# A change to a kernel

A Trainium2 kernel in raw Bass. Each change is traced through the code before it is run; then its result is given, and at the end why.

## The inputs

The reference program's inputs, by name, type and shape:

~~~text
L0_attn_x: float32 [8, 512, 128]
L0_attn_Wq: float32 [128, 128]
L0_attn_Wk: float32 [128, 128]
L0_attn_Wv: float32 [128, 128]
L0_attn_Wo: float32 [128, 128]
L0_attn_bo: float32 [128]
L0_ffn_Wr: float32 [128, 32]
L0_ffn_br: float32 [32]
L0_ffn_Wg_s: float32 [128, 64]
L0_ffn_bg_s: float32 [64]
L0_ffn_Wu_s: float32 [128, 64]
L0_ffn_bu_s: float32 [64]
L0_ffn_Wd_s: float32 [64, 128]
L0_ffn_bd_s: float32 [128]
L0_ffn_Wg: float32 [32, 128, 64]
L0_ffn_bg: float32 [32, 64]
L0_ffn_Wu: float32 [32, 128, 64]
L0_ffn_bu: float32 [32, 64]
L0_ffn_Wd: float32 [32, 64, 128]
L0_ffn_bd: float32 [32, 128]
L1_attn_w_qkv: float32 [128, 384]
L1_attn_w_out: float32 [128, 128]
L1_attn_b_out: float32 [128]
L1_attn_gamma: float32 [128]
L1_attn_beta: float32 [128]
L1_ffn_W1: float32 [8, 128, 512]
L1_ffn_b1: float32 [8, 512]
L1_ffn_W2: float32 [8, 512, 128]
L1_ffn_b2: float32 [8, 128]
L1_ffn_Wr: float32 [128, 8]
L1_ffn_br: float32 [8]
~~~

## The kernel

This version passes the check below. Parts that the changes do not touch are left out, as marked.

~~~python
from contextlib import ExitStack
import itertools
import numpy as np
import concourse.bass as bass
from concourse import mybir
ALU = mybir.AluOpType
ACT = mybir.ActivationFunctionType
AX_X = mybir.AxisListType.X
F32 = mybir.dt.float32
F32R = mybir.dt.float32r
BF16 = mybir.dt.bfloat16
U32 = mybir.dt.uint32
P = 128
D = 128
NB, S = 8, 512
NT = S // P
H, HD = 16, 8
E0, K0, I0 = 32, 8, 64
NP = E0 // 2
NPS = NP + 1
E1, I1 = 8, 512
HC = I1 // P
NJ = E1 * HC
LN_EPS = 1e-5
KERN_EPS = 1e-6
SCALE = float(HD) ** -0.5
NPART = 3
GQ = D // HD
QK_ROWS = 6 * HD
GATE0, UP0, DOWN0, WR0 = 0, NPS, 2 * NPS, 3 * NPS
NW0 = 3 * NPS + 1
WR1, UP1, DOWN1 = 0, 1, 1 + NJ
NW1 = 2 * NJ + 1
WO = 3
BG, BU, BDS, BR0, B1, B2, BR1 = 0, NPS, 2 * NPS, 2 * NPS + 1, 2 * NPS + 2, 2 * NPS + 2 + NJ, 2 * NPS + 2 + NJ + E1
NBIAS = BR1 + 1
C_ID, C_NEG, C_NEGT, C_SEL0, C_SEL1 = 0, P, 2 * P, 3 * P, 3 * P + NP * P
NCONST = C_SEL1 + E1 * P
C_OSEL = NCONST
NCONST_ALL = C_OSEL + 4 * (HD + 1)
STAGES = ("ffn0", "attn0", "ffn0", "ffn1", "attn1", "ffn1")
FIRST1 = 3
LAG = 3
NWB = 4
NGATE = 3
NU = 4
NH0, NH1 = 5, 4
NHID = 3
NW1_LOADS = 4
LOAD1 = NW1 * P // (NW1_LOADS * NB)
VC = HD + 1
QUAD = 4
NQ = H // QUAD
NBLK = S // 32
ONE = 1
ROUND = 16
DOWNS = ("down0", "down1", "down2")
TAIL = {
    ("ffn0", "ffn0"): ((0, "pe", "down0"), (1, "pe", "down1"), (2, "pe", "down2"), (2, "act", "y_out"), (4, "pe", "y_tok"), (5, "dve", "x_up")),
    ("attn0", "ffn0"): ((0, "pe", "down0"), (0, "pe", "down1"), (0, "pe", "down2"), (0, "act", "y_out"), (1, "pe", "y_tok"), (1, "dve", "x_up")),
    ("ffn1", "ffn0"): ((0, "pe", "down0"), (1, "pe", "down1"), (2, "pe", "down2"), (3, "act", "y_out"), (5, "pe", "y_tok"), (6, "dve", "x_up")),
    ("ffn1", "ffn1"): ((0, "pe", "down0"), (1, "pe", "down1"), (2, "pe", "down2"), (3, "dve", "combine"), (5, "pe", "y_tok"), (6, "dve", "x_up")),
    ("attn1", "ffn1"): ((0, "pe", "down0"), (0, "pe", "down1"), (0, "pe", "down2"), (0, "dve", "combine"), (0, "pe", "y_tok"), (0, "dve", "x_up")),
    ("attn0", "attn0"): ((1, "pe", "pv_2"), (4, "dve", "half"), (6, "dve", "fin"),
                         (16, "act", "aT_hi"), (17, "dve", "aT_lo"), (18, "pe", "proj"), (19, "dve", "res")),
    ("ffn0", "attn0"): ((0, "pe", "pv_2"), (0, "dve", "half"), (0, "dve", "fin"),
                        (7, "act", "aT_hi"), (7, "dve", "aT_lo"), (8, "pe", "proj"), (9, "dve", "res")),
    ("attn1", "attn1"): ((2, "dve", "half"), (3, "dve", "fin"), (4, "act", "aT_hi"), (5, "dve", "aT_lo"), (10, "pe", "proj"),
                         (11, "dve", "y_norm"), (12, "pool", "y_rstd"), (13, "dve", "y_scale"), (14, "pool", "y_add")),
    ("ffn1", "attn1"): ((0, "pe", "pv_last"), (0, "dve", "half"), (0, "dve", "fin"), (3, "act", "aT_hi"),
                        (3, "dve", "aT_lo"), (5, "pe", "proj"), (7, "dve", "y_norm"), (8, "pool", "y_rstd"), (10, "dve", "y_scale"), (11, "pool", "y_add")),
}
QKV_STEPS = (("pool", "keep"), ("pe", "q"), ("act", "q_hi"), ("dve", "q_lo"), ("pe", "k"), ("act", "k_hi"), ("dve", "k_lo"), ("pe", "v"), ("act", "v_out"))
NORM_STEPS = (("dve", "ln_a"), ("dve", "ln_b"), ("pool", "rstd"), ("dve", "xn_a"), ("dve", "xn_b"), ("pe", "turn"), ("act", "hi"), ("dve", "lo"))
ROUTE_STEPS = (("pe", "logits"), ("act", "lgT"), ("pe", "lg"), ("act", "aff"), ("dve", "top_a"), ("dve", "top_b"), ("dve", "top_c"),
               ("act", "exp"), ("dve", "top_d"), ("pe", "wT"), ("act", "wT_out"))
PREP = {
    "ffn0": ((0, 1, 1, 3, 4, 6, 6, 7), (8, 8, 9, 9, 10, 11, 12, 12, 13, 15, 15)),
    "ffn0 after attn0": ((4, 4, 5, 8, 8, 10, 10, 11), (12, 12, 13, 13, 13, 14, 14, 14, 15, 16, 16)),
    "attn0": ((0, 0, 0, 1, 1, 2, 2, 3), (5, 5, 6, 6, 7, 7, 7, 8, 9, 11, 11)),
    "ffn1": ((4, 5, 6, 8, 9, 12, 12, 14), (16, 16, 18, 18, 19, 20, 21, 23, 24, 27, 27)),
    "attn1": ((0, 0, 0, 1, 1, 3, 3, 4), (6, 6, 7, 7, 8, 8, 9, 9, 12, 14, 14)),
}
QKV_AT = {
    "ffn0": (None, 11, 11, 11, 12, 12, 12, 13, 14),
    "attn0": (None, 4, 4, 5, 6, 6, 7, 8, 8),
    "ffn1": (14, 17, 17, 18, 19, 19, 20, 21, 21),
    "attn1": (15, 6, 6, 6, 7, 7, 7, 8, 8),
}
LOAD_ORDER = (6, 2, 4, 0, 1, 3, 5, 7)
LOADS_FIRST = {"act": {"hi": (0,), "lgT": (1,), "wT_out": (2, 3)}, "dve": {"lo": (0,), "top_a": (1,), "end": (2, 3)}}
LOADS_LATER = {"act": {1: 4, 3: 5, 5: 6, 8: 7}, "dve": {2: 4, 4: 5, 6: 6, 9: 7}}
STAGED = 5
FIRST_PUT = {"ffn0": 16, "ffn1": 25}
W1_AT = (4, 7, 10, 13)
W1_BEFORE = (4, 8, 11, 14)
HEADS_BEFORE = (4, 6)
LAST_LOAD_BEFORE, FILL_ROWS_BEFORE = 6, 11
PC = 32
NROW = 3
PRING = 4
NS1 = NQ * NT
NF = 5
NS0 = NQ * NF
AHEAD = 8
NPAIR = 3
NP1 = 2 * NS1
PV_AT = ((-3,), (-2, -1), (), (0, 1), (2,), (3,), (4,), (5,), (6,), (7,), (), (8,), (9,), (10,), (11,), (12,))
ACT_BOTH = (0, 2, 10, 11, 13)
HALF_AT = {"attn0": 13, "attn1": 10}
PUT_AT = {"attn0": (11, 13, 18, 3), "attn1": (9, 10, 15, 2)}
Q_FILLS = ((0, ((3, 0),)), (1, ((3, 0),)), (0, ((2, 0), (0, 384))), (1, ((2, 0), (0, 384))), (None, ((1, 0),)))
K_FILLS = ((0, ((0, 0),)), (1, ((0, 0),)), (0, ((1, P), (3, 0))), (1, ((1, P), (3, 0))), (None, ((2, 0),)))
LOAD = 1024
MAX_AT = (4, 9, 14, 19)
USES = tuple(u for n in range(NS0) for u in (("q", n),) + ((("max", n),) if n in MAX_AT else ()) + (("k", n),))
AHEAD_USES = tuple((what, n - NS0) for what, n in USES if n >= NS0 - AHEAD and what != "k" and (what, n) != ("max", MAX_AT[-2]))
def max_quad(n):
    return (n + 1) // NF
def ring(use):
    what, n = use
    return (USES.index((what, n % NS0)) - (len(USES) if n < 0 else 0)) % NPAIR
class Steps:
    def __init__(self, sem, per):
        self.sem, self.per = sem, per
    def begin(self, visit):
        self.base, self.k = visit * self.per, 0
    def mark(self, ins):
        ins.then_inc(self.sem, 1)
        self.k += 1
        return self.base + self.k
    def end(self):
        assert self.k == self.per, (self.k, self.per)
SLOTS = {"ffn0": NPS, "attn0": NS0, "ffn1": NJ, "attn1": NS1}
BIAS_AT = 10
class AttnMemory:
    def __init__(self, which, alloc, part):
        def sb(name, shape, dt, stack=part):
            return alloc(name, shape, dt, stack)
        self.q_st = sb(which + "_q_st", [P, NQ, S], F32R)
        if which == "attn0":
            self.k_one = sb("k_one", [P, NQ, QUAD, S], F32R)
        else:
            self.k_st = sb(which + "_k_st", [P, NQ, S], F32R)
        self.parts = sb(which + "_parts", [P, 2, 2, S], F32R)
        self.v_tok = sb(which + "_v_tok", [P, NT, NQ, QUAD, HD], F32)
        self.v_st = sb(which + "_v_st", [P, NT, NQ, QUAD, PC], F32)
        self.attn = sb(which + "_attn", [P, NBLK, PC], F32)
        with ExitStack() as shared:
            stack = shared if which == "attn0" else part
            self.o_turn = sb(which + "_o_turn", [P, NBLK, PC], F32, stack)
            self.aT = sb(which + "_aT", [P, S], F32, stack)
        self.aT_hi, self.aT_lo = sb(which + "_aT_hi", [P, S], F32R), sb(which + "_aT_lo", [P, S], F32R)
        if which == "attn0":
            self.rmax = sb("rmax", [P, 2, NT, QUAD], F32)
def taken_by(m):
    return "act" if m % 2 == 0 or m // 2 in ACT_BOTH else "dve"
def taken(m, who):
    return sum(taken_by(i) == who for i in range(m))
def build(nc, x_in, w0, w1, wa, biases, bd3, rows, consts, out, scratch, mixed):
    nc.disable_value_cache = True
    ctx = ExitStack()
    with ctx:
        def sb(name, shape, dt, stack=ctx):
            return stack.enter_context(nc.sbuf_tensor(name, shape, dt))
        def sem(name):
            return ctx.enter_context(nc.semaphore(name))
        x = sb("x", [P, NB * NT, D], F32)
# ... lines 169 to 196 left out
        with ExitStack() as part:
            mem1 = AttnMemory("attn1", sb, part)
        w0_hi, w0_lo = sb("w0_hi", [P, NW0, P], F32R), sb("w0_lo", [P, NW0, P], F32R)
        aT_mix = mixed_sb
# ... lines 201 to 222 left out
        pair = [ctx.enter_context(nc.psum_tensor(f"pair{i}", [P, 2, S], F32)) for i in range(NPAIR)]
        bank6, bank7 = (ctx.enter_context(nc.psum_tensor(f"bank{i}", [P, S], F32)) for i in (6, 7))
        bank = [pair[i // 2][:, i % 2, :] for i in range(2 * NPAIR)] + [bank6, bank7]
# ... lines 226 to 245 left out
        u1_ready, hid1_ready, hi1a_ready, hi1v_ready, lo1p_ready, lo1v_ready, h1_used = map(sem, (
            "u1_ready", "hid1_ready", "hi1a_ready", "hi1v_ready", "lo1p_ready", "lo1v_ready", "h1_used"))
# ... lines 248 to 257 left out
        s1_ps, pv1_done = sem("s1_ps"), sem("pv1_done")
        p1_ready = {"act": sem("p1_act_ready"), "dve": sem("p1_dve_ready")}
        o_turned, eps_added, rden_ready, attn_ready = map(sem, ("o_turned", "eps_added", "rden_ready", "attn_ready"))
        aT_ready, aT_hi_ready, aT_lo_ready, o_ps = map(sem, ("aT_ready", "aT_hi_ready", "aT_lo_ready", "o_ps"))
# ... lines 262 to 279 left out
        class Chunk:
            def __init__(self, s, c):
                self.s, self.c, self.kind = s, c, STAGES[s]
                fixed = isinstance(c, int)
                self.first, self.last = fixed and c == 0, fixed and c == NB - 1
                self.very_first = self.first and s == 0
                self.causal = self.kind == "attn0"
                self.layer = 0 if self.causal else 1
                self.mem = {"attn0": mem0, "attn1": mem1}.get(self.kind)
                self.next_kind = STAGES[s + 1] if s + 1 < len(STAGES) else ""
                self.g_positive = not (self.first and STAGES[:s].count(self.kind) == 0)
            def stages_before(self, kind):
                return sum(a[:len(kind)] == kind for a in STAGES[:self.s])
            @property
            def G(self):
                return self.s * NB + self.c
            @property
            def g(self):
                return self.stages_before(self.kind) * NB + self.c
            @property
            def gf(self):
                return self.stages_before("ffn") * NB + (self.c if self.kind[:3] == "ffn" else 0)
            @property
            def ga(self):
                return self.stages_before("attn") * NB + self.c
            @property
            def parity(self):
                return self.c % 2
            @property
            def half(self):
                return 0 if self.kind[:4] == "attn" else self.parity
            def before(self):
                if self.first:
                    return Chunk(self.s - 1, NB - 1) if self.s else None
                return Chunk(self.s, self.c - 1)
            def after(self):
                if self.last:
                    return Chunk(self.s + 1, 0) if self.s + 1 < len(STAGES) else None
                return Chunk(self.s, self.c + 1)
        def settle(eng):
            if eng.engine not in passed:
                passed[eng.engine] = sem(f"passed{len(passed)}")
            eng.sem_inc(passed[eng.engine], 1)
        def products(eng, o, w_hi_, w_lo_, v_hi, v_lo, start=True, stop=True, **kw):
            eng.matmul(o, w_hi_, v_hi, start=start, stop=False, **kw)
            eng.matmul(o, w_hi_, v_lo, start=False, stop=False, **kw)
            return eng.matmul(o, w_lo_, v_hi, start=False, stop=stop, **kw)
        def reader(i, ring, n):
            if i >= ring:
                return i - ring + 1
            return max(r for r in range(n) if r % ring == i) + 1 - n
        def slot_steps(table, who, slot):
            return [step for at, engine, step in table if engine == who and at == slot]
        def prep_table(body_kind, kind, behind=""):
            norm, route = PREP[body_kind + (" after attn0" if body_kind == "ffn0" and behind == "attn0" else "")]
            steps = [(at, *step) for at, step in zip(norm, NORM_STEPS)]
            if kind[:3] == "ffn":
                return steps + [(at, *step) for at, step in zip(route, ROUTE_STEPS)]
            put = [(FIRST_PUT[body_kind], "pool", "put")] if body_kind in FIRST_PUT else []
            steps += [(at, *step) for at, step in zip(QKV_AT[body_kind], QKV_STEPS) if step[1] != "keep" or kind == "attn1"]
            return put + steps
        def run(eng, who, prep, tail_, main, between=None, begin=None):
            def body(s, c):
                ch = Chunk(s, c)
                before, after = ch.before(), ch.after()
                for slot in range(SLOTS[ch.kind]):
                    if before is not None:
                        for step in slot_steps(TAIL[ch.kind, before.kind], who, slot):
                            tail_(eng, step, before)
                    if after is not None:
                        for step in slot_steps(prep_table(ch.kind, after.kind, before.kind if before else ""), who, slot):
                            prep(eng, step, after)
                    main(eng, ch, slot)
            for _, engine, step in prep_table("ffn0", STAGES[0]):
                if engine == who:
                    for n in LOADS_FIRST.get(who, {}).get(step, ()):
                        cut_hi(eng, n) if who == "act" else cut_lo(eng, n)
                    prep(eng, step, Chunk(0, 0))
            if begin is not None:
# ... lines 359 to 370 left out
        def xs_of(ch):
            return x[:, bass.ds(ch.c * NT, NT), :]
        def gate_bank(k):
            return bank[(0, 1, 4)[k % NGATE]]
        def unit_bank(j):
            return bank[(0, 1, 2, 4)[j % NU]]
        def loaded(blocks):
            return w_lo_done, max(LOAD_ORDER.index(b * P // LOAD) for b in blocks) + 1
        def load_parts(n):
            return {(GATE0 + NP) * P // LOAD: 3, (DOWN0 + NP) * P // LOAD: 5, len(loads) - 1: 1 + QUAD}.get(LOAD_ORDER[n], 1)
        def cut_hi(eng, n):
            _, hi, _, cols = loads[n]
            eng.wait_ge(w_in[n % 4], 16 * sum(load_parts(m) for m in range(n % 4, n + 1, 4)))
            eng.activation(hi, stage_w[:, n % 4, 0:cols], ACT.Copy).then_inc(w_hi_done, 1)
        def cut_lo(eng, n):
            _, hi, lo, cols = loads[n]
            eng.wait_ge(w_hi_done, n + 1)
            eng.tensor_tensor(lo, stage_w[:, n % 4, 0:cols], hi.bitcast(F32), ALU.subtract).then_inc(w_lo_done, 1)
        def unit_of(k):
            return NP if k == 0 else k - 1
        def weight_rows(ch):
            return (hs, slice(0, E0)) if ch.kind == "ffn0" else (lgT, slice(0, E1))
        def weights_in(ch, i):
            uses = NP // NWB * 2 * ch.stages_before("ffn0") * NB + E1 // NWB * ch.stages_before("ffn1") * NB
            mine, each = (NP // NWB, 2) if ch.kind == "ffn0" else (E1 // NWB, 1)
            return wb_in[i % NWB], 16 * (uses + each * (mine * ch.c + i // NWB + 1))
        def row_of(i):
            return row[:, i, :].unsqueeze(1).broadcast_to([P, NT, D])
        def stacks_in(ch):
            return 32 * (ch.ga + 1) + 48 * (ch.g + 1 if ch.causal else NB)
        def filled(ch, use):
            what, n = use
            if what == "k":
                return p0_full, ch.g * NS0 + n + 1
            if what == "max":
                return q_full, NQ * ch.g + max_quad(n) + 1
            return s_used, ch.g * NS0 + n + AHEAD + 1
        def in_chunk(ch, use):
            return use[0] == "k" or not ch.last or use[1] < (NS0 - AHEAD if use[0] == "q" else MAX_AT[-1])
        def last_reader(ch, use):
            k = USES.index(use)
            for b in range(k - 1, -1, -1):
                if b % NPAIR == k % NPAIR and in_chunk(ch, USES[b]):
                    return filled(ch, USES[b])
            if ch.first:
                what, n = max((u for u in AHEAD_USES if ring(u) == k % NPAIR), key=AHEAD_USES.index)
                return (s_used, n + AHEAD + 1) if what == "q" else (q_full, 1)
            b = max(b for b in range(len(USES)) if b % NPAIR == k % NPAIR)
            return filled(ch.before(), USES[b])
        def pe_prep(eng, step, ch):
            w_hi_, w_lo_, blk, ne = (w0_hi, w0_lo, WR0, E0) if ch.kind == "ffn0" else (w1_hi, w1_lo, WR1, E1)
            if step == "turn":
# ... lines 423 to 430 left out
                elif not ch.very_first:
                    eng.wait_ge(wT_ready, ch.gf if ch.kind[:3] == "ffn" else ch.stages_before("ffn") * NB)
                    if not ch.first and ch.before().first and ch.s and STAGES[ch.s - 1] == "attn0":
                        eng.wait_ge(x_done, ONE + ch.G - 1)
                    if not ch.first and ch.before().first and ch.s and STAGES[ch.s - 1] == "attn1":
                        eng.wait_ge(tail.sem, 13 * (NB - 1) + 1)
                for t in range(NT):
                    ins = eng.transpose(bank7[:, t * P:(t + 1) * P], xn[:, t, :], ident[:, :])
                ins.then_inc(xnT_ps, 1)
            if step == "logits":
# ... lines 441 to 445 left out
                products(eng, bank7[:, :], w_hi_[:, blk, :], w_lo_[:, blk, :],
                         xnT_hi[:, ch.half, :], xnT_lo[:, ch.half, :]).then_inc(lgT_ps, 1)
            if step == "lg":
                eng.wait_ge(lgT_ready, ch.gf + 1)
# ... lines 450 to 453 left out
            if step == "wT":
                st = top0 if ch.kind == "ffn0" else top1
                eng.wait_ge(st.sem, ch.g * st.per + st.per)
                if ch.first and ch.s and STAGES[ch.s - 1] == "attn1":
                    eng.wait_ge(tail.sem, 13 * (NB - 2) + 1)
                for t in range(NT):
# ... lines 460 to 467 left out
            if step in ("q", "k"):
                i = "qk".index(step)
                products(eng, bank7[:, :], wa_hi[:, ch.layer, i, :], wa_lo[:, ch.layer, i, :],
                         xnT_hi[:, ch.half, :], xnT_lo[:, ch.half, :]).then_inc(proj_ps, 1)
            if step == "v":
                for t in range(NT):
                    ts = slice(t * P, (t + 1) * P)
                    ins = products(eng, bank7[:, ts], xnT_hi[:, ch.half, ts], xnT_lo[:, ch.half, ts],
                                   wa_hi[:, ch.layer, 2, :], wa_lo[:, ch.layer, 2, :])
                ins.then_inc(proj_ps, 1)
        def down0(eng, ch, p):
            eng.wait_ge(hi_ready, ch.g * NPS + p + 1)
            eng.wait_ge(lo_ready, ROUND + ch.g * NPS + p + 1)
            if p == 0 and ch.g_positive:
                eng.wait_ge(yT_ready, ch.g)
            if ch.very_first:
                eng.wait_ge(*loaded([DOWN0 + unit_of(p)]))
            ins = products(eng, bank[5][:, :], w0_hi[:, DOWN0 + unit_of(p), :], w0_lo[:, DOWN0 + unit_of(p), :],
                           h_hi[:, p % NH0, :], h_lo[:, p % NH0, :], start=(p == 0), stop=(p == NPS - 1))
            ins.then_inc(h_used, 1)
# ... lines 488 to 493 left out
            if j % HC == 0:
                eng.wait_ge(ze_ready, ROUND + ch.g * E1 + reader(e, 2, E1))
                if j == 0 and ch.s == FIRST1 and ch.first:
                    eng.wait_ge(yT_ready, ch.gf)
            ybank = bank[5 if e % 2 == 0 else 3]
            products(eng, ybank[:, :], w1_hi[:, DOWN1 + j, :], w1_lo[:, DOWN1 + j, :], h_hi[:, j % NH1, :], h_lo[:, j % NH1, :],
                     start=(j % HC == 0), stop=(j % HC == HC - 1)).then_inc(h1_used, 1)
        def pv0(eng, ch, quad, part):
            if part == 0:
                eng.wait_ge(v_put, NQ * ch.ga + quad + 1)
            if part == 0 and quad % 2 == 0 and not ch.first:
                eng.wait_ge(o_turned, 2 * ch.ga + quad // 2)
            elif part == 0 and quad == 2:
                eng.wait_ge(o_turned, 2 * ch.ga + 1)
            eng.wait_ge(p0_masked, ch.g * NS0 + quad * NF + (2, 4, 5)[part])
            for kb in ((0,), (1, 3), (2,))[part]:
                q0 = kb * P
                for j in range(QUAD):
                    fill = (j // 2, 2 + j // 2, 4)[part]
                    at = (0, P if kb == 1 else 0, 256 * (j // 2))[part]
                    ins = eng.matmul(bank6[PC * j:PC * (j + 1), q0:S], mem0.v_st[:, kb, quad, j, :],
                                     probs0[:, fill, j % 2, at:at + S - q0], start=(quad % 2 == 0 and kb == 0),
                                     stop=(quad % 2 == 1 and kb == 2), skip_group_check=True)
            ins.then_inc(pv0_done, 1)
        def taken_wait(ch, m):
            who, back = taken_by(m % NP1), 0 if m >= 0 else 1
            return p1_ready[who], ROUND + (ch.g - back) * taken(NP1, who) + taken(m % NP1 + 1, who)
        def pv1(eng, ch, n):
            quad, kb, i = n // NT, n % NT, ch.g * NS1 + n
            if kb == 0:
                eng.wait_ge(v_put, NQ * ch.ga + quad + 1)
            if n == 0 and ch.first:
                eng.wait_ge(x_done, ONE + ch.s * NB)
            if kb == 0 and quad % 2 == 0:
                eng.wait_ge(o_turned, 2 * ch.ga + quad // 2)
            for h in range(2):
                eng.wait_ge(*taken_wait(ch, 2 * n + h))
            for j in range(QUAD):
                ins = eng.matmul(bank6[PC * j:PC * (j + 1), :], mem1.v_st[:, kb, quad, j, :],
                                 probs[:, n % PRING, j, :], start=(n % 8 == 0), stop=(n % 8 == 7))
            ins.then_inc(pv1_done, 1)
        def pe_tail(eng, step, ch):
            mem = ch.mem
            if step in DOWNS:
                if ch.kind == "ffn0":
                    down0(eng, ch, NPS - LAG + DOWNS.index(step))
                else:
                    down1(eng, ch, NJ - LAG + DOWNS.index(step))
            if step == "y_tok":
                if ch.kind == "ffn0":
                    eng.wait_ge(yT_ready, ch.g + 1)
                else:
                    eng.wait_ge(acc_ready, ROUND + ch.g * E1 + E1)
                eng.wait_ge(x_done, ONE + ch.G)
                if ch.s == FIRST1 - 1 and ch.last or ch.s == FIRST1 and ch.first:
                    eng.wait_ge(b2_folded, 1)
                for t in range(NT):
                    ins = eng.transpose(bank6[:, t * P:(t + 1) * P], yT[:, t * P:(t + 1) * P], ident[:, :])
                ins.then_inc(y_tok, 1)
            if step == "pv_last":
                for m in PV_AT[0] + PV_AT[1]:
                    pv1(eng, ch, m + NS1)
            if step == "pv_2":
                pv0(eng, ch, NQ - 1, 2)
            if step == "proj":
                eng.wait_ge(aT_lo_ready, ch.ga + 1)
                if ch.kind == "attn1" and isinstance(ch.c, int) and ch.c == NB - 2:
                    eng.wait_ge(aff_ready, ch.gf + 1)
                elif ch.last or ch.causal and isinstance(ch.c, int) and ch.c == NB - 2:
                    eng.wait_ge(wT_ready, ch.gf + 1)
                    eng.wait_ge(x_done, ONE + ch.G)
                else:
                    eng.wait_ge(v_ready, ch.ga + 3)
                for t in range(NT):
                    ts = slice(t * P, (t + 1) * P)
                    ins = products(eng, bank7[:, ts], mem.aT_hi[:, ts], mem.aT_lo[:, ts],
                                   wa_hi[:, ch.layer, WO, :], wa_lo[:, ch.layer, WO, :])
                ins.then_inc(o_ps, 1)
        def pe_ffn0(eng, ch, p):
            base = ROUND + ch.g * NPS
            eng.wait_ge(hid_ready, base + reader(p, NGATE, NPS))
            if ch.very_first:
                eng.wait_ge(*loaded([GATE0 + unit_of(p), UP0 + unit_of(p)]))
            xh, xl = xnT_hi[:, ch.half, :], xnT_lo[:, ch.half, :]
            products(eng, gate_bank(p)[:, :], w0_hi[:, GATE0 + unit_of(p), :], w0_lo[:, GATE0 + unit_of(p), :], xh, xl).then_inc(g_ready, 1)
            if p:
                eng.wait_ge(prod_ready, base + reader(p, 2, NPS))
                products(eng, bank[2 + p % 2][:, :], w0_hi[:, UP0 + unit_of(p), :], w0_lo[:, UP0 + unit_of(p), :], xh, xl).then_inc(u_ready, 1)
            if p >= LAG:
                down0(eng, ch, p - LAG)
        def pe_ffn1(eng, ch, j):
            if j == 0 and ch.s == FIRST1 and ch.first:
                eng.wait_ge(w1_lo_done, ONE + NW1_LOADS * NB)
                eng.wait_ge(x_done, ONE + ch.G - 1)
                for e in range(E1):
                    shifted = range(e * HC + 1, (e + 1) * HC, 2)
                    for i, (k, w) in enumerate(itertools.product(shifted, (w1_hi, w1_lo))):
                        ins = eng.matmul(bank6[:, e:e + 1], w[:, DOWN1 + k, :].bitcast(F32), bias[:, B1 + k:B1 + k + 1],
                                         start=(i == 0), stop=(i == HC - 1))
                ins.then_inc(b2_ps, 1)
                eng.wait_ge(silu_ready, ROUND + ch.gf * NPS)
                eng.wait_ge(prod_ready, ROUND + ch.gf * NPS)
                eng.wait_ge(hid_ready, ROUND + ch.gf * NPS)
            behind = reader(j, NU, NJ) - 1
            eng.wait_ge(lo1v_ready if behind % 2 else hid1_ready, ROUND + ch.g * (NJ // 2) + behind // 2 + 1)
            products(eng, unit_bank(j)[:, :], w1_hi[:, UP1 + j, :], w1_lo[:, UP1 + j, :],
                     xnT_hi[:, ch.half, :], xnT_lo[:, ch.half, :]).then_inc(u1_ready, 1)
            if j >= LAG:
                down1(eng, ch, j - LAG)
        def heads_in(fill):
            which = Q_FILLS[fill][0]
            return range(QUAD) if which is None else (2 * which, 2 * which + 1)
        def scores_by_query(eng, ch, f, b):
            quad, fill = f // NF, f % NF
            if fill == 0:
                eng.wait_ge(st_in[quad], stacks_in(ch))
            for j in heads_in(fill):
                at0 = 256 * (j // 2) if fill == NF - 1 else 0
                for i, (qt, at) in enumerate(Q_FILLS[fill][1]):
                    w, at = (qt + 1) * P, at + at0
                    eng.matmul(pair[b][:, j % 2, at:at + w], mem0.q_st[:, quad, qt * P:(qt + 1) * P],
                               mem0.k_one[:, quad, j, 0:w], start=(i == 0 and at0 == 0), stop=True, skip_group_check=True)
            for half in range(2):
                if fill == NF - 1:
                    o = pair[b][:, half, :].rearrange("p (h s) -> p h s", h=2)[:, :, P:2 * P]
                else:
                    o = pair[b][:, half, (384, 384, 256, 256)[fill]:S]
                    if fill > 1:
                        o = o.rearrange("p (t s) -> p t s", s=P)
# ... lines 623 to 625 left out
        def scores_by_key(eng, ch, f, b):
            quad, fill = f // NF, f % NF
            if fill == 0:
                eng.wait_ge(q_full, NQ * ch.g + quad + 1)
            for j in heads_in(fill):
                at0 = 256 * (j // 2) if fill == NF - 1 else 0
                for i, (kb, at) in enumerate(K_FILLS[fill][1]):
                    w, at = S - kb * P, at + at0
                    ins = eng.matmul(pair[b][:, j % 2, at:at + w], mem0.k_one[:, quad, j, kb * P:(kb + 1) * P],
                                     mem0.q_st[:, quad, kb * P:S], start=(i == 0 and at0 == 0), stop=True, skip_group_check=True)
            ins.then_inc(st_ready, 1)
        def maxima_to_rows(eng, ch, quad, b):
            eng.wait_ge(neg_max.sem, 2 * (NQ * ch.g + quad + 1))
            eng.matmul(pair[b][:, 0, :], ident_r[:, :], mem0.q_st[:, quad, :], start=True, stop=False, skip_group_check=True)
            for t in range(NT):
                ins = eng.matmul(pair[b][:, 0, t * P:(t + 1) * P], mx[:, t, :], ident_r[:, :], start=False, stop=True, skip_group_check=True)
            ins.then_inc(q_ps, 1)
# ... lines 643 to 675 left out
        def pe_attn1(eng, ch, n):
# ... lines 677 to 681 left out
            for h in range(2):
# ... lines 683 to 689 left out
                ins.then_inc(s1_ps, 1)
            for m in PV_AT[n]:
                if m >= 0:
                    pv1(eng, ch, m)
                elif not ch.first:
                    pv1(eng, ch.before(), m + NS1)
        def act_prep(eng, step, ch):
            ne, br = (E0, BR0) if ch.kind == "ffn0" else (E1, BR1)
            if step == "hi":
                eng.wait_ge(xnT_ps, ONE + ch.G + 1)
                eng.activation(xnT_hi[:, ch.half, :], bank7[:, :], ACT.Copy).then_inc(xnT_hi_ready, 1)
            if step == "lgT":
                eng.wait_ge(lgT_ps, ch.gf + 1)
# ... lines 703 to 730 left out
        def act_tail(eng, step, ch):
            mem = ch.mem
            if step == "y_out":
                eng.wait_ge(h_used, ROUND + (ch.g + 1) * NPS)
                eng.activation(yT[:, :], bank[5][:, :], ACT.Identity, bias=bias[:, BDS:BDS + 1]).then_inc(yT_ready, 1)
            if step == "aT_hi":
                if ch.causal:
                    eng.wait_ge(mix_in, 16 * (ch.g + 1))
                    eng.wait_ge(attn_ready, 2 * ch.ga + (2 if ch.last else 3))
                else:
                    eng.wait_ge(aT_ready, ch.ga + 1)
                eng.activation(mem.aT_hi[:, :], (mixed_sb if ch.causal else mem.aT)[:, :], ACT.Copy).then_inc(aT_hi_ready, 1)
        def act_ffn0(eng, ch, p):
            def hi_part(q):
                eng.wait_ge(hid_ready, ROUND + ch.g * NPS + q + 1)
                eng.wait_ge(h_used, ROUND + ch.g * NPS + reader(q, NH0, NPS))
                eng.activation(h_hi[:, q % NH0, :], hid[:, unit_of(q) % NHID, :] if q else hs[:, :], ACT.Copy).then_inc(hi_ready, 1)
# ... lines 748 to 763 left out
        def act_ffn1(eng, ch, j):
# ... lines 765 to 767 left out
            if j % 2 == 0:
                i, half = j // 2, NJ // 2
                eng.wait_ge(u1_ready, ch.g * NJ + j + 1)
                eng.wait_ge(lo1p_ready, ROUND + ch.g * half + reader(i, NHID, half))
                eng.activation(hid[:, i % NHID, :], unit_bank(j)[:, :], ACT.Relu, bias=bias[:, B1 + j:B1 + j + 1]).then_inc(hid1_ready, 1)
                if j == 0 and ch.s == FIRST1 and ch.first:
                    eng.wait_ge(h_used, ROUND + ch.gf * NPS)
                eng.wait_ge(hid1_ready, ROUND + ch.g * half + i + 1)
                eng.wait_ge(h1_used, ROUND + ch.g * NJ + reader(j, NH1, NJ))
                eng.activation(h_hi[:, j % NH1, :], hid[:, i % NHID, :], ACT.Copy).then_inc(hi1a_ready, 1)
        def rows_to_stack(eng, ch, quad, b):
            eng.wait_ge(q_ps, NQ * ch.g + quad + 1)
            eng.activation(mem0.q_st[:, quad, :], pair[b][:, 0, :], ACT.Copy).then_inc(q_full, 1)
        def act_attn0(eng, ch, n):
            quad, fill = n // NF, n % NF
            if n == 0 and ch.first:
                rows_to_stack(eng, ch, 0, ring(("max", MAX_AT[-1] - NS0)))
                eng.wait_ge(x_done, ONE + ch.s * NB)
            if n in MAX_AT and in_chunk(ch, ("max", n)):
                rows_to_stack(eng, ch if max_quad(n) < NQ else ch.after(), max_quad(n) % NQ, ring(("max", n)))
            if quad or not ch.first:
                eng.wait_ge(pv0_done, 3 * (NQ * ch.g + quad - 1) + 1 + fill // 2)
            eng.wait_ge(st_ready, ch.g * NS0 + n + 1)
            eng.activation(probs0[:, fill, :, :], pair[ring(("k", n))][:, :, :], ACT.Exp).then_inc(p0_full, 1)
        def act_attn1(eng, ch, n):
            i = ch.g * NS1 + n
            if n == 0 and ch.first:
                eng.wait_ge(acc_ready, ROUND + ch.stages_before("ffn1") * NB * E1)
            eng.wait_ge(pv1_done, ROUND + i - PRING + 1)
            for m in (2 * n, 2 * n + 1):
                if taken_by(m) == "act":
                    eng.wait_ge(s1_ps, ch.g * NP1 + m + 1)
                    eng.activation(probs[:, n % PRING, 2 * (m % 2):2 * (m % 2) + 2, :], pair[m % NPAIR][:, :, :], ACT.Relu).then_inc(
                        p1_ready["act"], 1)
        def dve_prep(eng, step, ch):
            if step == "ln_a":
# ... lines 804 to 821 left out
            if step in ("xn_a", "xn_b"):
# ... lines 823 to 825 left out
                before = ch.before()
                if before is not None and before.kind == "attn1":
                    eng.wait_ge(kept, before.g + 1)
                for t in ((0, 1) if step == "xn_a" else (2, 3)):
# ... lines 830 to 833 left out
            if step == "lo":
                eng.wait_ge(xnT_hi_ready, ch.G + 1)
                eng.tensor_tensor(xnT_lo[:, ch.half, :], bank7[:, :], xnT_hi[:, ch.half, :].bitcast(F32),
                                  ALU.subtract).then_inc(xnT_lo_ready, 1)
            if step[:4] == "top_":
# ... lines 839 to 876 left out
        def over_experts(ap):
            return ap.broadcast_to([P, NT, E1])
# ... lines 879 to 956 left out
        def fold_bias(eng):
            eng.wait_ge(b2_ps, 1)
            eng.tensor_tensor(b2f[:, :], bank6[:, 0:E1], bias[:, B2:B2 + E1], ALU.add).then_inc(b2_folded, 1)
        def dve_ffn1(eng, ch, j):
# ... lines 961 to 973 left out
            if d >= 0 and d % HC == HC - 1:
                combine(eng, ch, d // HC)
        def take_half(eng, ch, half):
            mem, n = ch.mem, 2 * ch.ga + half
            if ch.causal:
                eng.wait_ge(pv0_done, 3 * (NQ * ch.g + 2 * half + 2))
                src = bank6
            else:
                eng.wait_ge(pv1_done, ROUND + ch.g * NS1 + (2 * half + 2) * NT)
                src = bank6
            eng.wait_ge(attn_ready, n)
            if ch.causal and half:
                eng.wait_ge(x_done, ONE + ch.G)
            eng.transpose(mem.o_turn[:, :, :].rearrange("p n c -> p (n c)"), src[:, :]).then_inc(o_turned, 1)
# ... lines 988 to 991 left out
            else:
                eng.tensor_scalar(rden[:, 0, :, :], o[:, :, :, HD], KERN_EPS, None, ALU.add).then_inc(eps_added, 1)
                eng.wait_ge(eps_added, 2 * ch.g + half + 1)
                eng.reciprocal(rden[:, 1, :, :], rden[:, 0, :, :]).then_inc(rden_ready, 1)
            eng.wait_ge(rden_ready, n + 1)
            if half == 0:
                eng.wait_ge(aT_ready, ch.ga)
            eng.tensor_tensor(
                mem.attn[:, :, 16 * half:16 * half + 16].rearrange("p n (g d) -> p n g d", d=HD), o[:, :, :, 0:HD],
                rden[:, 1, :, :].unsqueeze(3).broadcast_to([P, NBLK, 2, HD]), ALU.mult).then_inc(attn_ready, 1)
        def finish(eng, ch):
            mem = ch.mem
            eng.wait_ge(attn_ready, 2 * ch.ga + 2)
            if ch.causal:
                eng.wait_ge(perm_out, 64 * ch.g)
                dst = mem.aT[:, :].rearrange("p (q n b) -> p n b q", q=GQ, b=2)
            else:
                eng.wait_ge(aT_lo_ready, ch.ga)
                dst = mem.aT[:, :]
            eng.transpose(dst, mem.attn[:, :, :].rearrange("p n c -> p (n c)")).then_inc(aT_ready, 1)
# ... lines 1012 to 1051 left out
        def dve_attn1(eng, ch, n):
            i = ch.g * NS1 + n
            if n == HALF_AT["attn1"]:
                take_half(eng, ch, 0)
            eng.wait_ge(pv1_done, ROUND + i - PRING + 1)
            for m in (2 * n, 2 * n + 1):
                if taken_by(m) == "dve":
                    eng.wait_ge(s1_ps, ch.g * NP1 + m + 1)
                    eng.tensor_scalar(probs[:, n % PRING, 2 * (m % 2):2 * (m % 2) + 2, :], pair[m % NPAIR][:, :, :], 0.0, None,
                                      ALU.max).then_inc(p1_ready["dve"], 1)
        def dve_tail(eng, step, ch):
            if step == "combine":
                combine(eng, ch, E1 - 1)
            if step == "x_up":
                eng.wait_ge(y_tok, ch.gf + 1)
                settle(eng)
                eng.scalar_tensor_tensor(xs_of(ch), bank6[:, :].rearrange("p (t d) -> p t d", d=D), 0.5, xs_of(ch),
                                         ALU.mult, ALU.add).then_inc(x_done, 1)
            if step == "half":
                take_half(eng, ch, 1)
            if step == "fin":
                finish(eng, ch)
            if step == "aT_lo":
                eng.wait_ge(aT_hi_ready, ch.ga + 1)
                eng.tensor_tensor(ch.mem.aT_lo[:, :], (mixed_sb if ch.causal else ch.mem.aT)[:, :],
                                  ch.mem.aT_hi[:, :].bitcast(F32), ALU.subtract).then_inc(aT_lo_ready, 1)
            ob = bank7[:, :].rearrange("p (t d) -> p t d", d=D)
            if step == "res" and ch.causal:
# ... lines 1080 to 1105 left out
        def pool_prep(eng, step, ch):
            if step == "rstd":
                eng.wait_ge(ln_steps.sem, ch.G * 13 + 9)
                eng.tensor_tensor(rstd[:, :], ve[:, :], mhalf[:, :], ALU.pow).then_inc(rstd_ready, 1)
            if step == "keep":
                eng.wait_ge(ln_steps.sem, ch.G * 13 + 13)
                if not ch.first:
                    eng.wait_ge(x_done, ONE + ch.G - 1)
                eng.tensor_tensor(attn1_xk[:, ch.parity, :, :], xn[:, :, :], row_of(1), ALU.add).then_inc(kept, 1)
            if step == "put":
                for quad in range(NQ):
                    put_values(eng, ch, quad)
        def pool_tail(eng, step, ch):
            if step == "y_rstd":
                eng.wait_ge(y_var, ch.g + 1)
                eng.tensor_tensor(y_rstd[:, :], y_ve[:, :], mhalf[:, :], ALU.pow).then_inc(y_rstd_ready, 1)
            if step == "y_add":
                eng.wait_ge(tail.sem, 13 * ch.g + 13)
                xk = attn1_xk[:, ch.parity, :, :]
                eng.tensor_tensor(xk, xk, row_of(2), ALU.mult).then_inc(y_scaled, 1)
                eng.wait_ge(y_scaled, ch.g + 1)
                eng.wait_ge(x_biased, ch.ga + 1)
                eng.tensor_tensor(xs_of(ch), xs_of(ch), xk, ALU.add).then_inc(x_done, 1)
# ... lines 1129 to 1143 left out
        def pool_attn(eng, ch, slot):
            if slot == BIAS_AT:
                eng.wait_ge(ln_steps.sem, ch.G * 13 + 13)
                eng.tensor_tensor(xs_of(ch), xs_of(ch), row_of(0 if ch.causal else 3), ALU.add).then_inc(x_biased, 1)
            put_at = PUT_AT[ch.kind]
            if slot in put_at[:-1]:
                put_values(eng, ch.after(), put_at.index(slot))
            if slot == put_at[-1] and not ch.first:
                put_values(eng, ch, NQ - 1)
            if ch.causal:
                mask(eng, ch, slot)
        def mask(eng, ch, n):
            fill = n % NF
            eng.wait_ge(p0_full, ch.g * NS0 + n + 1)
            settle(eng)
            if fill < NF - 1:
                tile = probs0[:, fill, :, 0:P if fill < 2 else 2 * P]
            else:
                tile = probs0[:, fill, :, :].rearrange("p b (k s) -> p (b k) s", s=2 * P)[:, :, 0:P]
            eng.affine_select(tile, tile, pattern=[[0, 2 if fill < 2 else 4], [1, P]], compare_op=ALU.is_ge, fill=0.0,
                              base=0, channel_multiplier=-1).then_inc(p0_masked, 1)
# ... lines 1165 to 1190 left out
        def write_stacks(eng, ch):
            if not ch.first or not ch.causal:
                eng.wait_ge(st_in[NQ - 1], stacks_in(ch) - (80 if ch.causal else 32))
            for i in range(2):
                for part in range(2):
                    eng.wait_ge(lo_cut if part else hi_cut, 2 * ch.ga + i + 1)
                    rows_ = [r for r in range(NROW) if (r == (1 if i == 0 else 2)) == (part == 1)]
                    for r in rows_:
                        eng.dma_start(stacks[i, :, r * HD:(r + 1) * HD, :],
                                      ch.mem.parts[:, i, part, :].bitcast(F32)).then_inc(scr_w, 16)
# ... lines 1201 to 1216 left out
        def heads_out(eng, ch):
            eng.wait_ge(aT_ready, ch.ga + 1)
            settle(eng)
            heads = mixed[bass.ds(ch.ga, 1), :, :].rearrange("g (a j d) s -> g j a d s", j=QUAD, d=HD)[0]
            for j in range(QUAD):
                eng.dma_start(heads[j], ch.mem.aT[PC * j:PC * (j + 1), :]).then_inc(perm_out, 16)
        def heads_back(eng, ch):
            eng.wait_ge(perm_out, 64 * (ch.ga + 1))
            settle(eng)
            eng.wait_ge(aT_lo_ready, ch.ga)
            settle(eng)
            eng.dma_start(mixed_sb[:, :].rearrange("p (h r) -> p h r", h=H),
                          mixed[bass.ds(ch.ga, 1), :, :].rearrange("g (h d) (q r) -> g (d q) h r", d=HD, q=GQ)[0]).then_inc(mix_in, 16)
        def store_weights(eng, ch):
            ne = E0 if ch.kind == "ffn0" else E1
            src, rows_ = weight_rows(ch)
            eng.wait_ge(wT_ready, ch.gf + 1)
            settle(eng)
            eng.dma_start(weights[bass.ds(ch.gf, 1), 0:ne, :].rearrange("g e s -> (g e) s"), src[rows_, :]).then_inc(w_out, 16)
        def spread(eng, ch, i):
# ... lines 1237 to 1244 left out
            elif before is not None and before.kind == "ffn0":
                eng.wait_ge(prod_ready, ROUND + before.g * NPS + NP - NWB + i + 2)
            elif before is not None and before.kind == "attn1":
                eng.wait_ge(pv1_done, ROUND + NB * NS1)
            elif before is not None and before.kind == "ffn1":
# ... lines 1250 to 1256 left out
        def w1_piece(eng, ch, i):
            eng.wait_ge(w1_lo_done, ONE + NW1_LOADS * ch.c + i)
            eng.dma_start(stage_w1[:, :], w1[:, bass.ds((NW1_LOADS * ch.c + i) * LOAD1, LOAD1)]).then_inc(w1_in, 16)
# ... lines 1260 to 1283 left out
        def fill_rows(eng):
            eng.dma_start(row[:, :, :], rows).then_inc(row_in, 16)
            eng.wait_ge(zeroed, 2)
            for i, src in enumerate((mixed_sb, mem0.aT)):
                eng.dma_start(stacks[i, :, NROW * HD:PC, :], src[:, :]).then_inc(scr_w, 16)
# ... lines 1289 to 1358 left out
        def _(eng):
            for counts in (lo_ready, lo1p_ready):
                eng.sem_inc(counts, ROUND)
            eng.memset(mhalf[:, :], -0.5).then_inc(pool_init, 1)
            eng.memset(mixed_sb[:, :], 0.0).then_inc(zeroed, 1)
            eng.memset(mem0.aT[:, :], 1.0).then_inc(zeroed, 1)
            eng.wait_ge(zeroed, 2)
            eng.memset(hs[E0:I0, :], 0.0).then_inc(hs_zeroed, 1)
            eng.wait_ge(pool_init, 1)
            eng.wait_ge(hs_zeroed, 1)
            run(eng, "pool", pool_prep, pool_tail, pool_main)
        @block.scalar
        def _(eng):
            for counts in (silu_ready, hid1_ready, p1_ready["act"]):
                eng.sem_inc(counts, ROUND)
            eng.wait_ge(pool_init, 1)
# ... lines 1375 to 1378 left out
            def main(eng, ch, slot):
                if ch.kind == "ffn0":
                    if ch.very_first and slot in LOADS_LATER["act"]:
                        cut_hi(eng, LOADS_LATER["act"][slot])
                    act_ffn0(eng, ch, slot)
                elif ch.kind == "ffn1":
                    act_ffn1(eng, ch, slot)
                elif ch.kind == "attn1":
                    act_attn1(eng, ch, slot)
                else:
                    act_attn0(eng, ch, slot)
            run(eng, "act", act_prep, act_tail, main)
        @block.vector
        def _(eng):
            for counts in (x_done, w1_lo_done):
                eng.sem_inc(counts, ONE)
            for counts in (prod_ready, hid_ready, ze_ready, acc_ready, lo1v_ready, p1_ready["dve"]):
                eng.sem_inc(counts, ROUND)
            for e in range(E1):
                eng.memset(iota8[:, :, e], float(e)).then_inc(const_ready, 1)
            def begin():
                for n in LOADS_FIRST["dve"]["end"]:
                    cut_lo(eng, n)
                eng.wait_ge(bias_in, 32)
                eng.tensor_scalar(nb1[:, :], bias[:, B1:B1 + NJ], -1.0, None, ALU.mult).then_inc(const_ready, 1)
            def ones(s):
                if s + 1 < len(STAGES) and STAGES[s + 1] == "attn1":
                    eng.wait_ge(x_done, ONE + s * NB)
                    st = init1
# ... lines 1408 to 1419 left out
            def values_ones(st, mem):
                for half in range(2):
                    at = VC * half + HD
                    st.mark(eng.memset(mem.v_st[:, :, half:NQ:2, :, at:at + 1], 1.0))
            def main(eng, ch, slot):
                if ch.kind == "ffn0":
                    if ch.very_first and slot in LOADS_LATER["dve"]:
                        cut_lo(eng, LOADS_LATER["dve"][slot])
                    dve_ffn0(eng, ch, slot)
                elif ch.kind == "ffn1":
                    dve_ffn1(eng, ch, slot)
                elif ch.kind == "attn1":
                    dve_attn1(eng, ch, slot)
                else:
                    dve_attn0(eng, ch, slot)
            run(eng, "dve", dve_prep, dve_tail, main, ones, begin)
        @block.tensor
        def _(eng):
# ... lines 1438 to 1442 left out
            def main(eng, ch, slot):
                if ch.kind == "ffn0":
                    pe_ffn0(eng, ch, slot)
                elif ch.kind == "ffn1":
                    pe_ffn1(eng, ch, slot)
                elif ch.kind == "attn1":
                    pe_attn1(eng, ch, slot)
                else:
                    pe_attn0(eng, ch, slot)
            run(eng, "pe", pe_prep, pe_tail, main)
def _layout(i):
    pad = lambda a, n: np.concatenate([a, np.zeros(a.shape[:-1] + (n - a.shape[-1],), a.dtype)], -1)
# ... lines 1455 to 1468 left out
    bd3 = np.tile(f["L0_ffn_bd"], (NPART, 1))
    rows = np.tile(np.stack([f["L0_attn_bo"], f["L1_attn_b_out"], f["L1_attn_gamma"], f["L1_attn_beta"]])[None], (P, 1, 1))
# ... lines 1471 to 1486 left out
def kernel(**inputs):
# ... lines 1488 to 1491 left out
    for name, a in _layout(inputs).items():
        a = np.ascontiguousarray(a)
        arrays[f"in_{name}_dram"] = a
        args.append(nc.dram_tensor(f"in_{name}_dram", a.shape, mybir.dt.from_np(a.dtype), kind="ExternalInput").ap())
    out = nc.dram_tensor("out_0_dram", (P, NB * NT, D), F32, kind="ExternalOutput").ap()
    scratch = nc.dram_tensor("parts_dram", (2 * NB, 2, H, QK_ROWS, S), BF16, kind="Internal").ap()
    mixed = nc.dram_tensor("mixed_dram", (NB, P, S), F32, kind="Internal").ap()
# ... lines 1499 to 1503 left out
~~~

## The check

Each version is built for the chip and then run in the instruction-level simulator with its race detector on. The run must end, and the outputs must be finite and agree with the reference within bounds. A version can fail by a data race, a semaphore race, a deadlock, NaN or inf, wrong values, a read of memory that it has not written, or a refusal by the build. The simulator fills memory that was never written with NaN and refuses most reads of bytes that still belong to an earlier tile. The race detector takes semaphore waits and drains, with what follows from them, as order. Queue order serves between TensorE's matmuls and transposes, except in the row-tile case below; on another engine it does not order a compute instruction's write after an earlier compute instruction's read, whatever the distance. It also counts as data races, when nothing orders them, two engines on one PSUM bank and 32-partition quadrant, reads included; two matmuls from different row tiles of one tiling mode into one bank and quadrant; and two Pool instructions in which different Q7 cores both read or both write the same 16 partitions, the cores being counted from each operand's start partition. A wait on an engine's compute instruction covers its earlier compute instructions. Most reads of SBUF or PSUM bytes last written under another tensor's name are refused, padding included.

## Change 1, to the kernel above

~~~diff
--- before.py
+++ after.py
@@ -65,7 +65,7 @@
                          (16, "act", "aT_hi"), (17, "dve", "aT_lo"), (18, "pe", "proj"), (19, "dve", "res")),
     ("ffn0", "attn0"): ((0, "pe", "pv_2"), (0, "dve", "half"), (0, "dve", "fin"),
                         (7, "act", "aT_hi"), (7, "dve", "aT_lo"), (8, "pe", "proj"), (9, "dve", "res")),
-    ("attn1", "attn1"): ((2, "dve", "half"), (3, "dve", "fin"), (4, "act", "aT_hi"), (5, "dve", "aT_lo"), (10, "pe", "proj"),
+    ("attn1", "attn1"): ((3, "dve", "half"), (3, "dve", "fin"), (4, "act", "aT_hi"), (5, "dve", "aT_lo"), (11, "pe", "proj"),
                          (11, "dve", "y_norm"), (12, "pool", "y_rstd"), (13, "dve", "y_scale"), (14, "pool", "y_add")),
     ("ffn1", "attn1"): ((0, "pe", "pv_last"), (0, "dve", "half"), (0, "dve", "fin"), (3, "act", "aT_hi"),
                         (3, "dve", "aT_lo"), (5, "pe", "proj"), (7, "dve", "y_norm"), (8, "pool", "y_rstd"), (10, "dve", "y_scale"), (11, "pool", "y_add")),
@@ -79,7 +79,7 @@
     "ffn0 after attn0": ((4, 4, 5, 8, 8, 10, 10, 11), (12, 12, 13, 13, 13, 14, 14, 14, 15, 16, 16)),
     "attn0": ((0, 0, 0, 1, 1, 2, 2, 3), (5, 5, 6, 6, 7, 7, 7, 8, 9, 11, 11)),
     "ffn1": ((4, 5, 6, 8, 9, 12, 12, 14), (16, 16, 18, 18, 19, 20, 21, 23, 24, 27, 27)),
-    "attn1": ((0, 0, 0, 1, 1, 3, 3, 4), (6, 6, 7, 7, 8, 8, 9, 9, 12, 14, 14)),
+    "attn1": ((0, 0, 0, 2, 2, 3, 3, 4), (6, 6, 7, 7, 8, 8, 9, 9, 12, 14, 14)),
 }
 QKV_AT = {
     "ffn0": (None, 11, 11, 11, 12, 12, 12, 13, 14),
@@ -105,7 +105,7 @@
 AHEAD = 8
 NPAIR = 3
 NP1 = 2 * NS1
-PV_AT = ((-3,), (-2, -1), (), (0, 1), (2,), (3,), (4,), (5,), (6,), (7,), (), (8,), (9,), (10,), (11,), (12,))
+PV_AT = ((-3,), (-2,), (-1,), (0, 1), (2,), (3,), (4,), (5,), (6,), (7,), (), (8,), (9,), (10,), (11,), (12,))
 ACT_BOTH = (0, 2, 10, 11, 13)
 HALF_AT = {"attn0": 13, "attn1": 10}
 PUT_AT = {"attn0": (11, 13, 18, 3), "attn1": (9, 10, 15, 2)}
~~~

### Trace

1. The hunks, in diff order.
   - TAIL["attn1","attn1"]: "half" (reads bank6, increments o_turned) goes from slot 2 to 3, and "proj" (writes bank7, increments o_ps) from 10 to 11.
   - PREP["attn1"]: xn_a and xn_b go from slot 1 to 2 (they write xn, which turn reads).
   - PV_AT: the accumulation for m = -1 goes from entry 1 to entry 2. It touches bank6, the probs ring, pv1_done and v_st.

2. Order inside a slot: `run` issues tail steps, then prep, then main. TensorE main slot 2 now issues pv1 for the previous chunk's n = 15, and DVE slot 3 runs half and then fin. In `take_half` half 1 waits pv1_done >= ROUND + 16g + 16 for the previous chunk. The increment now comes from TensorE slot 2. Slots 0 to 2 on DVE need only counts up to ROUND + 16g' - 1 (n = 2, with g' the current chunk), that is n = 14 of the previous chunk, which slot 1 issues. No cycle arises there.

3. Can TensorE slot 3 overwrite bank6 before half reads it? pv1 for n = 0 has kb 0 and quad 0, so it waits `o_turned, 2 * ch.ga`, which is both halves of the previous chunk. The DVE transpose at the head of slot 3 gives that increment, and its only TensorE need, n = 15, is already issued. Order and progress both hold.

4. Probs ring, PRING = 4. Slot n = 3 writes ring entry 3, last read by n = 15 of the previous chunk. Both takers wait ROUND + i - 3, which at n = 3 is ROUND + 16g'. That count needs n = 15 complete, and TensorE issues it in slot 2. At n = 2 the count needs n = 14, issued in slot 1. A middle trip, n = 9, needs six current-chunk products (n = 0..5); n = 5 is issued in slot 7. At n = 15 twelve are needed, n = 11 being issued in slot 14.

5. Could xn at slot 2 starve turn at slot 3? DVE main 1 needs previous n = 13 (TensorE slot 0) and scores m = 3 (TensorE slot 1). Pool's rstd is at slot 0. DVE therefore reaches xn without TensorE slot 3, and turn follows. `kept` comes from Pool slot 15 of the preceding body, or slot 14 where that body is ffn1's. Turn's full wait list is partly left out, but the producer still lies in an earlier slot.

6. proj at slot 11 sits in TensorE's tail, and y_norm at DVE slot 11 consumes o_ps. To reach it DVE passes main 10, where half 0 needs n = 0..7; n = 7 is issued in slot 9. The bank7 users q, k, v and v_out are at slots 6 to 8, and v_ready covers them. For c = 6 aff is at slot 7, and wT at slot 14 waits tail.sem 13*6 + 1. The aT_hi overwrite at the next slot 4 follows aT_ready, which follows pv1_done from after proj on TensorE. That closes too.

7. put_values for quad 3 at Pool slot 2 rewrites v_st, which n = 15 still reads. Its waits are left out, so nothing is concluded from it.

8. Who else uses PV_AT? `pe_tail` has `if step == "pv_last": for m in PV_AT[0] + PV_AT[1]: pv1(eng, ch, m + NS1)`. Before, this was (-3, -2, -1), giving n = 13, 14, 15. Now it is (-3, -2), giving n = 13 and 14. Step "pv_last" belongs to ("ffn1","attn1"), slot 0, with ch = attn1 chunk 7. Does anything else issue n = 15 for chunk 7? `pe_attn1` issues negative m only for `ch.before()` inside an attn1 body, and chunk 7 is followed by ffn1 chunk 0. PV_AT[2] is never visited for it.

9. Counting products: chunks 0 to 6 give 7*16 = 112. Chunk 7 gives n = 0..12 in its own body, 13, plus two from pv_last, for a total of 127. In ffn1 slot 0 DVE runs `take_half(eng, ch, 1)`, whose wait is `pv1_done, ROUND + ch.g * NS1 + (2 * half + 2) * NT` = ROUND + 112 + 16 = ROUND + 128. The semaphore stops at ROUND + 127. DVE never leaves that wait. Without it there is no aT_ready, so ACT's aT_hi at slot 3 and TensorE's proj at slot 5 stall too. The accumulation group, whose stop is at n % 8 == 7, also stays unfinished, but its reader never starts.

10. Weighing: the moves within attn1 bodies are ordered on the printed lines. The missing final product is certain on every schedule and is met at the first ffn1 slot after attn1. The forecast is a hang, with DVE waiting for a pv1_done count that no instruction supplies.

Verdict before the run: it deadlocks (chance of passing: 2 in 100).

### Result

The version failed with a data race.

~~~text
PsumBankConflict: PSUM bank conflict (core 0): PE WRITE(pair0) and the earlier Activation READ(pair0) both use PSUM bank 0, partitions 0-31, and nothing orders them: the earlier instruction is Activation instruction #1407 and engine PE is only synchronized with Activation instructions through #1406.
Prior Instruction I-6416 : ACT Activation wait:S[s1_ps]>=255 out=[dt.float32@probs_set+6144:[[8192, 128], [1, 1024]]] in=[dt.float32@pair0_set:[[1024, 128], [1, 1024]], 0, 1, 0] func=ActivationFunctionType.Relu  update:S[p1_act_ready]++1
Current Instruction I-22463 :  PE Matmult wait:S[hid1_ready]>=143 out=[dt.float32@pair0_set:[[1024, 128], [1, 512]]] in=[dt.float32r@xnT_hi_set:[[1024, 128], [1, 512]], dt.float32r@w1_hi_set+128:[[8320, 128], [1, 128]]] start_tensor_calc=True stop_tensor_calc=False tile_size=(128, 128) tile_position=(0, 0) 
~~~

## Trying a fix

Step 8 found it: `pv_last` no longer issues n = 15. The ACT read with `s1_ps` >= 255 is m = 30 (224 + 30 + 1), for which that `pv1` waited. The PE write with `hid1_ready` >= 143 is ffn1's j = 0 into pair0. `PV_AT[2]` must join the drain.

~~~diff
--- before.py
+++ after.py
@@ -552,5 +552,5 @@
                 ins.then_inc(y_tok, 1)
             if step == "pv_last":
-                for m in PV_AT[0] + PV_AT[1]:
+                for m in PV_AT[0] + PV_AT[1] + PV_AT[2]:
                     pv1(eng, ch, m + NS1)
             if step == "pv_2":
~~~

The drain issues n = 13, 14, 15 again, so TensorE waits for the takers of m = 30 and 31 before ffn1 writes pair0, and `pv1_done` reaches ROUND + 128, which half 1 needs. The shifts inside attn1 bodies stay. The remaining risk lies there: `put_values` at Pool slot 2 and the full wait list of turn are left out, and a wait there may have relied on an old slot. The printed waits close, so a pass is likely. Chance of passing: 85 in 100.

The patched version passed the check.

The run confirms that the third entry in the drain closes the race and that the check ends; the patched version was not run on a chip. The patch cures the fault by bringing back the lost call with its waits. It gives up none of the change, whose slot moves all stay. The forecast's worry over `put_values` and turn rested on left-out lines, and no hunk was tested alone.

## Why change 1 failed

The rule comes from the check: two engines on one PSUM bank and quadrant need order, reads included. Before the change, `for h in range(2): eng.wait_ge(*taken_wait(ch, 2 * n + h))` inside the drain's last `pv1` gave TensorE that order ahead of ffn1's first unit. A chip is harmed too: the Trainium skill's PSUM page says such overlap raises `PSUM_COLLISION` with wrong reads, and an early write could replace unread scores. Whether they overlap was not run. Independently, DVE's `take_half` waits for a count one above what arrives, so the chip would hang.

The trace in hindsight. Steps 8 and 9 found the lost n = 15 and counted it correctly: 127 products against the 128 that DVE awaits. Step 10 then took the hang as the outcome. Step 9 followed only the lost increment into `take_half`, `aT_hi` and `proj`, and did not look at what TensorE writes before the missing DVE results stop it.

No step listed the waits that left with the call. `run` issues `pe_ffn1` at j = 0 right after `pv_last`, in the same slot 0. TensorE therefore reaches the unordered write without DVE's half, so the detector can report it before the simulator stops. The hang was hidden by the earlier report and never shown by a run; in the patched version the count reaches what DVE awaits.

To carry over. When a schedule table moves a step out of entries that another routine also reads, list both the increments and the waits of the lost call. Follow the issuing engine to its next write of the banks those waits protected before ranking a hang first.
